# Graph network with edge-feature messages, window aggregation and residual output

A Trainium2 kernel in raw Bass, and a series of changes to it. Each change is traced through the code, then its result is given.

The vector engine takes `bn_stats` of every tile of `out_acc`, which the sync engine loads from `x_t` in the parts of `PARTS`; the scalar engine takes the square root of `var` into `std`, and `reciprocal` turns it into `rstd` for the normalisation. The normalised rows are transposed, encoded by a matmul and stored to `h_table`, while `out_acc` gathers the residual and each layer's output projection. In each layer the gpsimd queue gathers source rows, the tensor engine makes edge terms and sums messages through one-hot windows, and the vector engine adds the windows into `agg_t`. Two-step node matmuls then make the next `h`. Every engine runs its own block, and named semaphores with counted waits order all transfers between them and, outside the tensor engine, repeated writes within them.

## The inputs

The reference program's inputs, by name, type and shape:

~~~text
x: float32 [12500, 128]
src: int32 [212500]
dst: int32 [212500]
edge_attr_16: float32 [212500, 16]
L0_gnn_enc_w: float32 [128, 128]
L0_gnn_enc_b: float32 [128]
L0_gnn_edge_w: float32 [3, 16, 128]
L0_gnn_edge_b: float32 [3, 128]
L0_gnn_mlp_w1: float32 [3, 128, 256]
L0_gnn_mlp_b1: float32 [3, 256]
L0_gnn_mlp_w2: float32 [3, 256, 128]
L0_gnn_mlp_b2: float32 [3, 128]
L0_gnn_eps: float32 [3]
L0_gnn_out_w: float32 [512, 128]
L0_gnn_out_b: float32 [128]
~~~

## The kernel

This version passes the check below.

~~~python
import concourse.bass as bass
from concourse import mybir
from contextlib import ExitStack
P = 128
D = 128
KE = 16
WIN = 64
TG = 4
GC = 2
CB = 4
TC = TG * GC
GB = GC * CB
GR = 4
UNITS = (4, 3)
TB = sum(UNITS)
def gnn_kernel(nc, x_t, src_t, dst_t, dst_g, ea_t, enc_w, enc_b, edge_w, edge_b, w1, b1, w2, b2,
               eps, out_w, out_b, out):
    f32, i32 = mybir.dt.float32, mybir.dt.int32
    ALU, ACT, AX = mybir.AluOpType, mybir.ActivationFunctionType, mybir.AxisListType
    NT = x_t.shape[1] // D
    NP = NT * P
    NI = NT // TB
    NTE = src_t.shape[1]
    NB = NTE // (TC * CB)
    NCH = NB * CB
    NG = NCH * GC
    L = w1.shape[0]
    HC = w1.shape[2] // D
    UO = (0, UNITS[0])
    PARTS = (0, NI // 4, NI // 2, NI)
    assert NT % TB == 0 and NTE % (TC * CB) == 0 and NG <= P * GR and HC == 2 and NI % 2 == 0
    h_table = nc.dram_tensor("h_table", (2 * NP, D), f32).ap()
    src_l = nc.dram_tensor("src_l", (L, P, NTE), i32).ap()
    h_rows = h_table.rearrange("(t p) d -> p t d", p=P)
    spans_dram = nc.dram_tensor("spans", (2, NG), i32).ap()
    ctx = ExitStack()
    with ctx:
        def sb(name, shape, dt=f32):
            return ctx.enter_context(nc.sbuf_tensor(name, shape, dt))
        def sem(name):
            return ctx.enter_context(nc.semaphore(name))
        def sems(name, n):
            return [sem(f"{name}{i}") for i in range(n)]
        out_acc = sb("out_acc", [P, NT, D])
        agg_t = sb("agg_t", [P, NP + WIN])
        rows = sb("rows", [P, CB, TC, D])
        msg = [sb(f"msg{i}", [P, TG, D]) for i in range(2)]
        onehot = [sb(f"onehot{i}", [P, TG, WIN]) for i in range(2)]
        attr = [sb(f"attr{i}", [KE + 1, TC * P]) for i in range(CB)]
        idx = [sb(f"idx{i}", [P, TC], i32) for i in range(CB)]
        dst_rel = sb("dst_rel", [P, NTE])
        dst_far = sb("dst_far", [P, NTE])
        dst_i = sb("dst_i", [P, NTE], i32)
        dst_n = sb("dst_n", [NG // GR, GR, TG * P], i32)
        lo = sb("lo", [NG // GR, 2, GR])
        span = sb("span", [NG // GR, GR])
        spans_i = sb("spans_i", [NG // GR, 2, GR], i32)
        base_row = sb("base_row", [1, NG], i32)
        far_row = sb("far_row", [1, NG], i32)
        span_row = sb("span_row", [1, NG], i32)
        base_all = sb("base_all", [P, NG], i32)
        span_max = sb("span_max", [1, 1], i32)
        src_i = dst_far[:, :].bitcast(i32)
        later_lo = [sb(f"later_lo{i}", [1, NB]) for i in range(2)]
        ends_i = sb("ends_i", [1, NI], i32)
        ends = sb("ends", [1, NI])
        below = dst_n[0:1, :, :].rearrange("a g e -> a (g e)").bitcast(f32)[:, 0:NB * NI]\
            .rearrange("a (b i) -> a b i", i=NI)
        no_far = sb("no_far", [1, 1])
        stop_f = sb("stop_f", [1, NB])
        node_stop = sb("node_stop", [1, NB + 1], i32)
        extra = sb("extra", [1, 1], i32)
        iota_i = sb("iota_i", [P, WIN], i32)
        iota = sb("iota", [P, WIN])
        ident = sb("ident", [P, P])
        encw = sb("encw", [P, D])
        encb = sb("encb", [P, 1])
        edgew = sb("edgew", [KE + 1, L, D])
        w1s = sb("w1s", [P, HC * D])
        w2s = sb("w2s", [P, HC, D])
        b1s = sb("b1s", [P, L * HC])
        b2s = sb("b2s", [P, L])
        outw = sb("outw", [P, L + 1, D])
        outb = sb("outb", [P, D])
        eps1 = sb("eps1", [P, L + 1])
        lneps = sb("lneps", [P, 1])
        stats = sb("stats", [P, NT, 6])
        mean = sb("mean", [P, NT])
        dif = sb("dif", [P, NT])
        var = sb("var", [P, NT])
        vs = sb("vs", [P, NT])
        std = sb("std", [P, NT])
        rstd = sb("rstd", [P, NT])
        nmr = sb("nmr", [P, NT])
        hn = [sb(f"hn{u}", [P, n, D]) for u, n in enumerate(UNITS)]
        hid = [sb(f"hid{u}", [P, HC, n * P]) for u, n in enumerate(UNITS)]
        h_t = [sb(f"h_t{u}", [P, n * P]) for u, n in enumerate(UNITS)]
        h_n = [sb(f"h_n{u}", [P, n, D]) for u, n in enumerate(UNITS)]
        bank = [ctx.enter_context(nc.psum_tensor(f"bank{i}", [P, 512], f32)) for i in range(8)]
        e_ps, agg_ps = bank[0:2], bank[2:4]
        z_ps, h_ps = bank[4:6], bank[6:8]
        turn_ps, o0_ps = e_ps, agg_ps
        tr_ps, o_ps = z_ps, h_ps
        src_up = rows[:, :, :, :].rearrange("p q t d -> p (q t d)").bitcast(i32)[:, 0:NTE]
        s_par = sem("s_par")
        s_x = sems("s_x", len(PARTS) - 1)
        s_dst = sem("s_dst")
        s_dst_t = sem("s_dst_t")
        s_span = sem("s_span")
        s_sp_out = sem("s_sp_out")
        s_sp_in = sem("s_sp_in")
        s_const = sem("s_const")
        s_cpy = sem("s_cpy")
        s_ready = sem("s_ready")
        s_src = sem("s_src")
        s_src_up = sem("s_src_up")
        s_fill = sem("s_fill")
        s_src_out = sem("s_src_out")
        s_var = sem("s_var")
        s_std = sem("s_std")
        s_stats = sem("s_stats")
        s_norm = sem("s_norm")
        hn_ready = sems("hn_ready", 2)
        hn_turned = sems("hn_turned", 2)
        hn_moved = sems("hn_moved", 2)
        outb_added = sems("outb_added", 2)
        z_done = sems("z_done", 2)
        hid_ready = sems("hid_ready", 2)
        h_done = sems("h_done", 2)
        h_ready = sems("h_ready", 2)
        seeded = sems("seeded", 2)
        tr_done = sems("tr_done", 2)
        o_done = sems("o_done", 2)
        rows_ready = sems("rows_ready", 2)
        stored = sems("stored", 2)
        o_added = sems("o_added", 2)
        s_w = sem("s_w")
        idx_in = sems("idx_in", CB)
        attr_in = sems("attr_in", CB)
        gathered = [sems(f"gathered{q}_", GC) for q in range(CB)]
        e_done = sem("e_done")
        hot = sem("hot")
        summed = sem("summed")
        msg_ready = sem("msg_ready")
        agg_done = sem("agg_done")
        added = sem("added")
        agg_all = sem("agg_all")
        f_next, f_idx, f_attr, f_rows, f_got, f_e, f_hot, f_sum, f_msg, f_agg, f_add, f_shift = (
            sem(n) for n in ("f_next", "f_idx", "f_attr", "f_rows", "f_got", "f_e", "f_hot", "f_sum", "f_msg",
                             "f_agg", "f_add", "f_shift"))
        s_out = sem("s_out")
        s_passed = {eng.engine: sem(f"s_passed_{name}") for name, eng in (
            ("pool", nc.gpsimd), ("act", nc.scalar), ("pe", nc.tensor), ("dve", nc.vector))}
        N_PAR = 9
        block = ctx.enter_context(nc.Block())
        def take(eng, s, n):
            eng.wait_ge(s, n)
            eng.sem_clear(s)
        def wait_apart(eng, s, n):
            eng.wait_ge(s, n)
            eng.sem_inc(s_passed[eng.engine], 1)
        def load_extra(eng):
            eng.wait_ge(s_ready, 1)
            return eng.value_load(extra[0:1, 0:1], min_val=0, max_val=NP // WIN + 1)
        def far_passes(eng, n, one_pass, after=None):
            with eng.If(n > 0):
                with eng.Fori(0, n):
                    one_pass()
                if after:
                    after()
        def nodes_before(eng, b, node_body):
            first = eng.value_load(node_stop[0:1, bass.ds(b, 1)], min_val=0, max_val=NI)
            stop = eng.value_load(node_stop[0:1, bass.ds(b + 1, 1)], min_val=0, max_val=NI)
            with eng.If(first < stop):
                with eng.Fori(first, stop) as i:
                    node_body(i)
        def nodes_left(eng, node_body):
            first = eng.value_load(node_stop[0:1, NB:NB + 1], min_val=0, max_val=NI)
            with eng.If(first < NI):
                with eng.Fori(first, NI) as i:
                    node_body(i)
        @block.sync
        def _(sp):
            def load_x(part):
                t = slice(PARTS[part] * TB, PARTS[part + 1] * TB)
                sp.dma_start(out_acc[:, t, :], x_t[:, t.start * D:t.stop * D].rearrange("p (t d) -> p t d", d=D))\
                  .then_inc(s_x[part], 16)
            load_x(0)
            load_x(1)
            sp.dma_start(encw[:, :], enc_w).then_inc(s_par, 16)
            sp.dma_start(encb[:, :], enc_b).then_inc(s_par, 16)
            sp.dma_start(edgew[0:KE, :, :], edge_w.rearrange("l k n -> k l n")).then_inc(s_par, 16)
            sp.dma_start(edgew[KE:KE + 1, :, :], edge_b.rearrange("(a l) n -> a l n", a=1)).then_inc(s_par, 16)
            sp.dma_start(b1s[:, :], b1).then_inc(s_par, 16)
            sp.dma_start(b2s[:, :], b2).then_inc(s_par, 16)
            sp.dma_start(outw[:, :, :], out_w.rearrange("(l k) n -> k l n", k=D)).then_inc(s_par, 16)
            sp.dma_start(outb[:, :], out_b.partition_broadcast(P)).then_inc(s_par, 16)
            sp.dma_start(eps1[:, 0:L], eps.partition_broadcast(P)).then_inc(s_par, 16)
            load_x(2)
            sp.dma_start(dst_n[:, :, :], dst_g.rearrange("c (g e) -> c g e", g=GR)).then_inc(s_dst, 16)
            sp.dma_start(src_i, src_t).then_inc(s_src, 16)
            sp.dma_start(dst_i[:, :], dst_t).then_inc(s_dst_t, 16)
            for l in range(0, L, 2):
                sp.dma_start(src_l[l, :, :], src_t).then_inc(s_src_out, 16)
            sp.wait_ge(s_span, 1)
            for i in range(2):
                sp.dma_start(spans_dram[i, :].rearrange("(c g) -> c g", g=GR), spans_i[:, i, :])\
                  .then_inc(s_sp_out, 16)
            sp.wait_ge(s_sp_out, 32)
            sp.dma_start(base_row[:, :], spans_dram[0:1, :]).then_inc(s_sp_in, 16)
            sp.dma_start(far_row[:, :], spans_dram[0:1, :]).then_inc(s_sp_in, 16)
            sp.dma_start(span_row[:, :], spans_dram[1:2, :]).then_inc(s_sp_in, 16)
            sp.dma_start(base_all[:, :], spans_dram[0, :].partition_broadcast(P)).then_inc(s_sp_in, 16)
            sp.wait_ge(s_src_up, 1)
            for l in range(1, L, 2):
                sp.dma_start(src_l[l, :, :], src_up).then_inc(s_src_out, 16)
            with sp.Fori(0, NI) as i:
                for u, w in enumerate(UNITS):
                    sp.wait_ge(rows_ready[u], i + 2)
                    sp.dma_start(h_rows[:, bass.ds(i * TB + UO[u], w), :], h_n[u][:, :, :]).then_inc(stored[u], 16)
                sp.dma_start(h_rows[:, bass.ds(i * TB + NT, TB), :],
                             x_t[:, bass.ds(i * (TB * D), TB * D)].rearrange("p (t d) -> p t d", d=D))\
                  .then_inc(s_fill, 16)
            sp.wait_ge(s_const, CB)
            sp.wait_ge(s_src_out, 16 * L)
            with sp.Fori(0, L) as l:
                layer_src = src_l[bass.ds(l, 1), :, :].rearrange("a p t -> (a p) t")
                def far_pass():
                    with sp.Fori(0, NG) as g:
                        take(sp, f_next, 1)
                        sp.dma_start(idx[0][:, 0:TG], layer_src[:, bass.ds(g * TG, TG)]).then_inc(f_idx, 16)
                        sp.dma_start(attr[0][0:KE, 0:TG * P], ea_t[:, bass.ds(g * (TG * P), TG * P)])\
                          .then_inc(f_attr, 16)
                for u in range(2):
                    sp.wait_ge(h_ready[u], l * NI + (NI + 1))
                sp.dma_start(w1s[:, :], w1[bass.ds(l, 1), :, :].rearrange("a k n -> (a k) n")).then_inc(s_w, 16)
                sp.dma_start(w2s[:, :, :], w2[bass.ds(l, 1), :, :].rearrange("a (c p) n -> (a p) c n", p=D))\
                  .then_inc(s_w, 16)
                with sp.Fori(0, NB) as b:
                    n = l * NB + b
                    for q in range(CB):
                        c = b * CB + q
                        sp.wait_ge(summed, n * GB + (q + 1) * GC)
                        sp.dma_start(idx[q][:, :], layer_src[:, bass.ds(c * TC, TC)]).then_inc(idx_in[q], 16)
                        sp.dma_start(attr[q][0:KE, :], ea_t[:, bass.ds(c * (TC * P), TC * P)])\
                          .then_inc(attr_in[q], 16)
                far_passes(sp, load_extra(sp), far_pass)
            with sp.Fori(0, NI) as i:
                for u, w in enumerate(UNITS):
                    tile = i * TB + UO[u]
                    sp.wait_ge(o_added[u], i + (L * NI + 2))
                    sp.dma_start(out[:, bass.ds(tile * D, w * D)].rearrange("p (t d) -> p t d", d=D),
                                 out_acc[:, bass.ds(tile, w), :]).then_inc(s_out, 16)
            sp.wait_ge(s_out, 16 * 2 * NI)
        @block.gpsimd
        def _(g):
            for q in range(CB):
                g.memset(attr[q][:, :], 1.0).then_inc(s_const, 1)
            g.memset(ident[:, :], 0.0).then_inc(s_const, 1)
            g.iota(iota_i[:, :], pattern=[[1, WIN]], base=0, channel_multiplier=0).then_inc(s_const, 1)
            g.wait_ge(s_const, CB + 2)
            g.affine_select(out=ident[:, :], in_=ident[:, :], compare_op=ALU.not_equal, fill=1.0, base=0,
                            pattern=[[-1, P]], channel_multiplier=1).then_inc(s_const, 1)
            g.iota(ends_i[:, :], pattern=[[TB * P, NI]], base=TB * P, channel_multiplier=0).then_inc(s_const, 1)
            g.memset(node_stop[:, 0:1], 0.0).then_inc(s_const, 1)
            g.memset(agg_t[:, NP:NP + WIN], 0.0).then_inc(s_const, 1)
            g.memset(eps1[:, L:L + 1], 0.0).then_inc(s_const, 1)
            g.memset(lneps[:, :], 1e-5).then_inc(s_const, 1)
            for u in range(2):
                g.sem_inc(stored[u], 16)
            g.wait_ge(s_src, 16)
            g.tensor_scalar(src_up, src_i, float(NP), None, ALU.add).then_inc(s_src_up, 1)
            g.wait_ge(s_par, 16 * N_PAR)
            with g.Fori(0, NI) as i:
                for u, w in enumerate(UNITS):
                    acc = out_acc[:, bass.ds(i * TB + UO[u], w), :]
                    g.wait_ge(hn_ready[u], i + 1)
                    g.tensor_tensor(acc, acc, outb[:, :].unsqueeze(1).broadcast_to([P, w, D]), ALU.add)\
                     .then_inc(outb_added[u], 1)
            g.wait_ge(s_fill, 16 * NI)
            def gather(dst, index):
                return g.indirect_dma_start(dst, None, h_table, bass.IndirectOffsetOnAxis(ap=index, axis=0))
            def far_pass():
                with g.Fori(0, NG):
                    take(g, f_idx, 16)
                    for j in range(TG):
                        gather(rows[:, 0, j, :], idx[0][:, j:j + 1]).then_inc(f_rows, 16)
                    g.wait_ge(f_rows, 16 * TG)
                    g.inc_swdge_sem([f_rows], [16 * TG], mode="sub")
                    g.sem_inc(f_got, 1)
            with g.Fori(0, L) as l:
                for u in range(2):
                    g.wait_ge(stored[u], l * (NI * 16) + (NI + 1) * 16)
                g.sem_inc(s_passed[g.engine], 1)
                with g.Fori(0, NB) as b:
                    n = l * NB + b
                    for q in range(CB):
                        g.wait_ge(idx_in[q], n * 16 + 16)
                        wait_apart(g, msg_ready, n * GB + (q + 1) * GC)
                        for k in range(GC):
                            for j in range(TG):
                                t = k * TG + j
                                gather(rows[:, q, t, :], idx[q][:, t:t + 1]).then_inc(gathered[q][k], 16)
                far_passes(g, load_extra(g), far_pass)
        @block.scalar
        def _(act):
            act.sem_inc(msg_ready, GB)
            for u in range(2):
                act.sem_inc(hid_ready[u], HC)
                act.sem_inc(h_ready[u], 1)
            act.wait_ge(s_const, CB + 8)
            act.wait_ge(s_par, 16 * N_PAR)
            def store(u, i, n, ph):
                act.wait_ge(rows_ready[u], n + 2)
                act.dma_start(h_rows[:, bass.ds(ph % 2 * NT + i * TB + UO[u], UNITS[u]), :], h_n[u][:, :, :])\
                   .then_inc(stored[u], 16)
            def take_h(u, n, func, bias):
                act.wait_ge(h_done[u], n + 1)
                act.wait_ge(o_done[u], n + 1)
                wait_apart(act, seeded[u], n + 1)
                nc.scalar.activation(h_t[u][:, :], h_ps[u][:, 0:UNITS[u] * P], func, bias=bias)\
                  .then_inc(h_ready[u], 1)
            def normalise(i):
                for u, w in enumerate(UNITS):
                    act.wait_ge(hn_turned[u], i + 1)
                    for j in range(w):
                        t = i * TB + (UO[u] + j)
                        last = nc.scalar.activation(
                            hn[u][:, j:j + 1, :], out_acc[:, bass.ds(t, 1), :], ACT.Relu,
                            bias=nmr[:, bass.ds(t, 1)], scale=rstd[:, bass.ds(t, 1)])
                    last.then_inc(hn_ready[u], 1)
            def take_h0(i):
                for u in range(2):
                    take_h(u, i, ACT.Identity, encb[:, 0:1])
            act.wait_ge(s_var, 1)
            nc.scalar.activation(std[:, :], var[:, :], ACT.Sqrt, bias=lneps[:, 0:1]).then_inc(s_std, 1)
            act.wait_ge(s_norm, 1)
            normalise(0)
            with act.Fori(0, NI - 1) as i:
                normalise(i + 1)
                take_h0(i)
            take_h0(NI - 1)
            def far_pass():
                with act.Fori(0, NG):
                    take(act, f_sum, 1)
                    nc.scalar.activation(msg[0][:, :, :], rows[:, 0, 0:TG, :], ACT.Relu).then_inc(f_msg, 1)
            n_far = load_extra(act)
            with act.Fori(0, L) as l:
                def node_body(i):
                    n = l * NI + i
                    for u, w in enumerate(UNITS):
                        for c in range(HC):
                            wait_apart(act, z_done[u], n * HC + (c + 1))
                            nc.scalar.activation(hid[u][:, c, :], z_ps[c][:, 0:w * P], ACT.Relu,
                                                 bias=b1s[:, bass.ds(l * HC + c, 1)]).then_inc(hid_ready[u], 1)
                    for u in range(2):
                        take_h(u, n + NI, ACT.Relu, b2s[:, bass.ds(l, 1)])
                    for u in range(2):
                        store(u, i, n + NI, l + 1)
                with act.Fori(0, NB) as b:
                    nodes_before(act, b, node_body)
                    n = l * NB + b
                    for k in range(GB):
                        q, t = k // GC, k % GC * TG
                        act.wait_ge(summed, n * GB + (k + 1 + GB))
                        act.wait_ge(agg_done, n * GB + (k + 1))
                        nc.scalar.activation(msg[k % 2][:, :, :], rows[:, q, t:t + TG, :], ACT.Relu)\
                          .then_inc(msg_ready, 1)
                far_passes(act, n_far, far_pass)
                nodes_left(act, node_body)
            for u in range(2):
                act.wait_ge(stored[u], (L + 1) * NI * 16 + 16)
        @block.tensor
        def _(pe):
            pe.sem_inc(agg_done, 2)
            for u in range(2):
                pe.sem_inc(o_done[u], 1)
                pe.sem_inc(hn_turned[u], 1)
            pe.wait_ge(s_const, CB + 8)
            pe.wait_ge(s_par, 16 * N_PAR)
            def publish(n, ph, o_ps, wait_o):
                for u, w in enumerate(UNITS):
                    pe.wait_ge(h_ready[u], n + 2)
                    pe.wait_ge(rows_ready[u], n + 1)
                    for j in range(w):
                        last = nc.tensor.transpose(tr_ps[u][:, j * P:(j + 1) * P], h_t[u][:, j * P:(j + 1) * P],
                                                   ident[:, :])
                    last.then_inc(tr_done[u], 1)
                for u, w in enumerate(UNITS):
                    if wait_o:
                        pe.wait_ge(o_added[u], n + 1)
                    for j in range(w):
                        last = nc.tensor.matmul(o_ps[u][:, j * P:(j + 1) * P], h_t[u][:, j * P:(j + 1) * P],
                                                outw[:, bass.ds(ph, 1), :].rearrange("p a n -> p (a n)"),
                                                start=True, stop=True)
                    last.then_inc(o_done[u], 1)
            def turn(i):
                for u, w in enumerate(UNITS):
                    pe.wait_ge(hn_ready[u], i + 1)
                    pe.wait_ge(hn_moved[u], i + 1)
                    for j in range(w):
                        last = nc.tensor.transpose(turn_ps[u][:, j * P:(j + 1) * P], hn[u][:, j, :], ident[:, :])
                    last.then_inc(hn_turned[u], 1)
            def encode(i):
                for u, w in enumerate(UNITS):
                    pe.wait_ge(hn_moved[u], i + 2)
                    pe.wait_ge(h_ready[u], i + 1)
                    nc.tensor.matmul(h_ps[u][:, 0:w * P], encw[:, :], hid[u][:, 0, :], start=True, stop=True)\
                      .then_inc(h_done[u], 1)
            turn(0)
            with pe.Fori(0, NI - 1) as i:
                encode(i)
                turn(i + 1)
                publish(i, 0, o0_ps, True)
            encode(NI - 1)
            publish(NI - 1, 0, o0_ps, True)
            def edge_terms(dst, cols, l):
                for j in range(TG):
                    last = nc.tensor.matmul(dst[:, j * D:(j + 1) * D], cols[:, j * P:(j + 1) * P],
                                            edgew[:, bass.ds(l, 1), :].rearrange("p a n -> p (a n)"),
                                            start=True, stop=True)
                return last
            def window_sums(dst, m, hot_m):
                for j in range(TG):
                    last = nc.tensor.matmul(dst[:, 0:WIN], m[:, j, :], hot_m[:, j, :],
                                            start=(j == 0), stop=(j == TG - 1))
                return last
            n_far = load_extra(pe)
            with pe.Fori(0, L) as l:
                def far_pass():
                    with pe.Fori(0, NG):
                        take(pe, f_attr, 16)
                        edge_terms(e_ps[0], attr[0], l).then_inc(f_e, 1)
                        take(pe, f_hot, 1)
                        take(pe, f_msg, 1)
                        window_sums(agg_ps[0], msg[0], onehot[0]).then_inc(f_agg, 1)
                def node_body(i):
                    n = l * NI + i
                    for u, w in enumerate(UNITS):
                        cols = agg_t[:, bass.ds((i * TB + UO[u]) * P, w * P)]
                        for c in range(HC):
                            if u == 0:
                                pe.wait_ge(rows_ready[c], n + (NI + 1))
                            else:
                                pe.wait_ge(hid_ready[0], n * HC + (c + 1 + HC))
                            nc.tensor.matmul(z_ps[c][:, 0:w * P], w1s[:, c * D:(c + 1) * D], cols,
                                             start=True, stop=True).then_inc(z_done[u], 1)
                    for u, w in enumerate(UNITS):
                        pe.wait_ge(o_added[u], n + (NI + 1))
                        for c in range(HC):
                            pe.wait_ge(hid_ready[u], n * HC + (c + 1 + HC))
                            last = nc.tensor.matmul(h_ps[u][:, 0:w * P], w2s[:, c, :], hid[u][:, c, :],
                                                    start=(c == 0), stop=(c == HC - 1))
                        last.then_inc(h_done[u], 1)
                    publish(n + NI, l + 1, o_ps, False)
                def node_body_between(i, adds):
                    wait_apart(pe, added, adds)
                    node_body(i)
                wait_apart(pe, s_w, l * 32 + 32)
                with pe.Fori(0, NB) as b:
                    n = l * NB + b
                    nodes_before(pe, b, lambda i: node_body_between(i, n * GB + 2))
                    def sums(k):
                        pe.wait_ge(msg_ready, n * GB + (k + 1 + GB))
                        pe.wait_ge(hot, n * GB + (k + 1))
                        pe.wait_ge(added, n * GB + (k + 1))
                        window_sums(agg_ps[k % 2], msg[k % 2], onehot[k % 2]).then_inc(agg_done, 1)
                    for k in range(GB):
                        q, t = k // GC, k % GC * TG
                        if k % GC == 0:
                            wait_apart(pe, attr_in[q], n * 16 + 16)
                        wait_apart(pe, summed, n * GB + (k + GB - 1))
                        edge_terms(e_ps[k % 2], attr[q][:, t * P:(t + TG) * P], l).then_inc(e_done, 1)
                        if k:
                            sums(k - 1)
                    sums(GB - 1)
                far_passes(pe, n_far, far_pass)
                wait_apart(pe, agg_all, l + 1)
                nodes_left(pe, node_body)
        @block.vector
        def _(dve):
            dve.sem_inc(summed, GB)
            dve.sem_inc(added, 2)
            for u in range(2):
                dve.sem_inc(hn_moved[u], 1)
                dve.sem_inc(seeded[u], 1)
                dve.sem_inc(rows_ready[u], 1)
                dve.sem_inc(o_added[u], 1)
            v = nc.vector
            step = [0]
            def own(ins):
                step[0] += 1
                ins.then_inc(s_cpy, 1)
                dve.wait_ge(s_cpy, step[0])
            for part in range(len(PARTS) - 1):
                dve.wait_ge(s_x[part], 16)
                for t in range(PARTS[part] * TB, PARTS[part + 1] * TB):
                    v.bn_stats(stats[:, t, :], out_acc[:, t, :]).then_inc(s_stats, 1)
            dve.wait_ge(s_stats, NT)
            own(v.tensor_tensor(dif[:, :], stats[:, :, 1], stats[:, :, 4], ALU.subtract))
            own(v.tensor_tensor(dif[:, :], dif[:, :], dif[:, :], ALU.mult))
            own(v.tensor_tensor(vs[:, :], stats[:, :, 2], stats[:, :, 5], ALU.add))
            own(v.tensor_scalar(vs[:, :], vs[:, :], 1.0 / D, None, ALU.mult))
            v.scalar_tensor_tensor(out=var[:, :], in0=dif[:, :], scalar=0.25, in1=vs[:, :], op0=ALU.mult,
                                   op1=ALU.add).then_inc(s_var, 1)
            own(v.tensor_tensor(mean[:, :], stats[:, :, 1], stats[:, :, 4], ALU.add))
            dve.wait_ge(s_std, 1)
            own(v.reciprocal(rstd[:, :], std[:, :]))
            v.scalar_tensor_tensor(out=nmr[:, :], in0=mean[:, :], scalar=-0.5, in1=rstd[:, :], op0=ALU.mult,
                                   op1=ALU.mult).then_inc(s_norm, 1)
            def publish(i, n, ph, o_ps, first=False):
                for u, w in enumerate(UNITS):
                    dve.wait_ge(tr_done[u], n + 1)
                    dve.wait_ge(stored[u], n * 16 + 16)
                    v.tensor_copy(h_n[u][:, :, :], tr_ps[u][:, 0:w * P].rearrange("p (t d) -> p t d", d=D))\
                     .then_inc(rows_ready[u], 1)
                for u, w in enumerate(UNITS):
                    v.tensor_scalar(agg_t[:, bass.ds((i * TB + UO[u]) * P, w * P)], h_t[u][:, :],
                                    eps1[:, bass.ds(ph, 1)], None, ALU.mult).then_inc(seeded[u], 1)
                for u, w in enumerate(UNITS):
                    dve.wait_ge(o_done[u], n + 2)
                    if first:
                        dve.wait_ge(outb_added[u], n + 1)
                    acc = out_acc[:, bass.ds(i * TB + UO[u], w), :]
                    v.tensor_tensor(acc, o_ps[u][:, 0:w * P].rearrange("p (t d) -> p t d", d=D), acc, ALU.add)\
                     .then_inc(o_added[u], 1)
            def move_turned(i):
                for u, w in enumerate(UNITS):
                    dve.wait_ge(hn_turned[u], i + 2)
                    v.tensor_copy(hid[u][:, 0, :], turn_ps[u][:, 0:w * P]).then_inc(hn_moved[u], 1)
            dve.wait_ge(s_dst, 16)
            v.tensor_reduce(lo[:, 0, :], dst_n[:, :, :], AX.X, ALU.min).then_inc(s_cpy, 1)
            move_turned(0)
            v.tensor_reduce(lo[:, 1, :], dst_n[:, :, :], AX.X, ALU.max).then_inc(s_cpy, 1)
            step[0] += 2
            dve.wait_ge(s_cpy, step[0])
            own(v.tensor_tensor(span[:, :], lo[:, 1, :], lo[:, 0, :], ALU.subtract))
            own(v.tensor_copy(spans_i[:, 0, :], lo[:, 0, :]))
            v.tensor_copy(spans_i[:, 1, :], span[:, :]).then_inc(s_span, 1)
            dve.wait_ge(s_const, CB + 8)
            dve.wait_ge(s_par, 16 * N_PAR)
            own(v.tensor_scalar(eps1[:, :], eps1[:, :], 1.0, None, ALU.add))
            with dve.Fori(0, NI - 1) as i:
                move_turned(i + 1)
                publish(i, i, 0, o0_ps, first=True)
            publish(NI - 1, NI - 1, 0, o0_ps, first=True)
            own(v.tensor_copy(iota[:, :], iota_i[:, :]))
            own(v.tensor_copy(ends[:, :], ends_i[:, :]))
            dve.wait_ge(s_sp_in, 64)
            dve.wait_ge(s_dst_t, 16)
            own(v.tensor_tensor(dst_rel[:, :].rearrange("p (g t) -> p g t", t=TG),
                                dst_i[:, :].rearrange("p (g t) -> p g t", t=TG),
                                base_all[:, :].unsqueeze(2).broadcast_to([P, NG, TG]), ALU.subtract))
            own(v.tensor_copy(dst_far[:, :], dst_rel[:, :]))
            own(v.tensor_reduce(span_max[:, :], span_row[:, :], AX.X, ALU.max))
            own(v.tensor_single_scalar(extra[:, :], span_max[:, :], WIN.bit_length() - 1, ALU.arith_shift_right))
            cur = 0
            own(v.tensor_reduce(later_lo[cur][:, :], base_row[:, :].rearrange("a (b g) -> a b g", g=GB), AX.X, ALU.min))
            reach = 1
            while reach < NB:
                own(v.tensor_tensor(later_lo[1 - cur][:, 0:NB - reach], later_lo[cur][:, 0:NB - reach],
                                    later_lo[cur][:, reach:NB], ALU.min))
                own(v.tensor_copy(later_lo[1 - cur][:, NB - reach:NB], later_lo[cur][:, NB - reach:NB]))
                cur, reach = 1 - cur, 2 * reach
            own(v.tensor_tensor(below, later_lo[cur][:, :].unsqueeze(2).broadcast_to([1, NB, NI]),
                                ends[:, :].unsqueeze(1).broadcast_to([1, NB, NI]), ALU.is_ge))
            own(v.tensor_reduce(stop_f[:, :], below, AX.X, ALU.add))
            own(v.tensor_scalar(no_far[:, :], extra[:, :], 0.0, None, ALU.is_equal))
            own(v.tensor_scalar(node_stop[:, 1:NB + 1], stop_f[:, :], no_far[:, 0:1], None, ALU.mult))
            dve.sem_inc(s_ready, 1)
            def one_hot(dst, rel, g):
                return v.tensor_tensor(dst[:, :, :], iota[:, :].unsqueeze(1).broadcast_to([P, TG, WIN]),
                                       rel[:, bass.ds(g * TG, TG)].unsqueeze(2).broadcast_to([P, TG, WIN]),
                                       ALU.is_equal)
            def load_base(table, g):
                return dve.value_load(table[0:1, bass.ds(g, 1)], min_val=0, max_val=NP)
            def add_window(base, ps):
                cols = agg_t[:, bass.ds(base, WIN)]
                return v.tensor_tensor(cols, ps[:, 0:WIN], cols, ALU.add)
            def far_pass():
                v.tensor_scalar(dst_far[:, :], dst_far[:, :], float(WIN), None, ALU.subtract).then_inc(f_shift, 1)
                v.tensor_scalar(far_row[:, :], far_row[:, :], float(WIN), float(NP), ALU.add, ALU.min)\
                 .then_inc(f_shift, 1)
                take(dve, f_shift, 2)
                with dve.Fori(0, NG) as g:
                    dve.sem_inc(f_next, 1)
                    one_hot(onehot[0], dst_far, g).then_inc(f_hot, 1)
                    take(dve, f_e, 1)
                    take(dve, f_got, 1)
                    v.tensor_tensor(rows[:, 0, 0:TG, :], e_ps[0][:, :].rearrange("p (t d) -> p t d", d=D),
                                    rows[:, 0, 0:TG, :], ALU.add).then_inc(f_sum, 1)
                    base = load_base(far_row, g)
                    take(dve, f_agg, 1)
                    add_window(base, agg_ps[0]).then_inc(f_add, 1)
                    take(dve, f_add, 1)
            def windows_back():
                v.tensor_copy(dst_far[:, :], dst_rel[:, :]).then_inc(f_shift, 1)
                v.tensor_copy(far_row[:, :], base_row[:, :]).then_inc(f_shift, 1)
                take(dve, f_shift, 2)
            n_far = load_extra(dve)
            with dve.Fori(0, L) as l:
                for u in range(2):
                    wait_apart(dve, seeded[u], l * NI + (NI + 1))
                def node_body(i):
                    publish(i, l * NI + i + NI, l + 1, o_ps)
                with dve.Fori(0, NB) as b:
                    nodes_before(dve, b, node_body)
                    n = l * NB + b
                    def accumulate(k):
                        base = load_base(base_row, b * GB + k)
                        dve.wait_ge(agg_done, n * GB + (k + 3))
                        dve.wait_ge(added, n * GB + (k + 2))
                        add_window(base, agg_ps[k % 2]).then_inc(added, 1)
                    for k in range(GB):
                        q, t = k // GC, k % GC * TG
                        dve.wait_ge(agg_done, n * GB + (k + 1))
                        one_hot(onehot[k % 2], dst_rel, b * GB + k).then_inc(hot, 1)
                        dve.wait_ge(e_done, n * GB + (k + 1))
                        dve.wait_ge(gathered[q][k % GC], n * (16 * TG) + 16 * TG)
                        part = rows[:, q, t:t + TG, :]
                        v.tensor_tensor(part, e_ps[k % 2][:, :].rearrange("p (t d) -> p t d", d=D), part, ALU.add)\
                         .then_inc(summed, 1)
                        if k:
                            accumulate(k - 1)
                    accumulate(GB - 1)
                wait_apart(dve, added, l * NG + (NG + 2))
                far_passes(dve, n_far, far_pass, windows_back)
                dve.sem_inc(agg_all, 1)
                nodes_left(dve, node_body)
def _layout(a, tiles_up_to):
    import numpy as np
    n = a.shape[0]
    rows = -(-n // (P * tiles_up_to)) * P * tiles_up_to
    padded = np.zeros((rows, *a.shape[1:]), a.dtype)
    padded[:n] = a
    return np.ascontiguousarray(np.moveaxis(padded.reshape(-1, P, *a.shape[1:]), 0, 1)).reshape(P, -1)
def kernel(x, src, dst, edge_attr_16, L0_gnn_enc_w, L0_gnn_enc_b, L0_gnn_edge_w, L0_gnn_edge_b, L0_gnn_mlp_w1,
           L0_gnn_mlp_b1, L0_gnn_mlp_w2, L0_gnn_mlp_b2, L0_gnn_eps, L0_gnn_out_w, L0_gnn_out_b):
    import numpy as np
    import concourse.bacc as bacc
    from concourse.bass_utils import run_bass_kernel_spmd
    x, src, dst, ea = (np.asarray(a) for a in (x, src, dst, edge_attr_16))
    n, e = x.shape[0], src.shape[0]
    ep = -(-e // (P * TC * CB)) * P * TC * CB
    dst_p = np.full(ep, n, dst.dtype)
    dst_p[:e] = dst
    ea_p = np.zeros((KE, ep), ea.dtype)
    ea_p[:, :e] = ea.T
    arrays = {
        "x_t": _layout(x, TB),
        "src_t": _layout(src, TC * CB),
        "dst_t": _layout(dst_p, TC * CB),
        "dst_g": dst_p.reshape(-1, P * TG * GR),
        "ea_t": ea_p,
        "enc_w": np.asarray(L0_gnn_enc_w),
        "enc_b": np.asarray(L0_gnn_enc_b).reshape(D, 1),
        "edge_w": np.asarray(L0_gnn_edge_w),
        "edge_b": np.asarray(L0_gnn_edge_b),
        "w1": np.asarray(L0_gnn_mlp_w1),
        "b1": np.ascontiguousarray(np.asarray(L0_gnn_mlp_b1).reshape(-1, D).T),
        "w2": np.asarray(L0_gnn_mlp_w2),
        "b2": np.ascontiguousarray(np.asarray(L0_gnn_mlp_b2).T),
        "eps": np.asarray(L0_gnn_eps),
        "out_w": np.asarray(L0_gnn_out_w),
        "out_b": np.asarray(L0_gnn_out_b),
    }
    nc = bacc.Bacc("TRN2", target_bir_lowering=False, num_devices=1)
    args = {k: nc.dram_tensor(k, a.shape, mybir.dt.from_np(a.dtype), kind="ExternalInput").ap()
            for k, a in arrays.items()}
    args["out"] = nc.dram_tensor("out", arrays["x_t"].shape, mybir.dt.float32, kind="ExternalOutput").ap()
    gnn_kernel(nc, **args)
    r = run_bass_kernel_spmd(nc, [arrays], core_ids=[0])
    got = r.results[0]["out"].reshape(P, -1, D)
    return np.moveaxis(got, 1, 0).reshape(-1, D)[:n]
~~~

## The check

Each version is built for the chip and then run in the instruction-level simulator with its race detector on. The run must end, and the outputs must be finite and agree with the reference within bounds. A version can fail by a data race (a PSUM bank conflict among them), a semaphore race, a deadlock, NaN or inf, wrong values, a read of memory that it has not written, or a refusal by the build. The simulator fills memory that was never written with NaN and refuses most reads of bytes that still belong to an earlier tile.

## Change 1, to the kernel above

~~~diff
--- before.py
+++ after.py
@@ -27,7 +27,7 @@
     L = w1.shape[0]
     HC = w1.shape[2] // D
     UO = (0, UNITS[0])
-    PARTS = (0, NI // 4, NI // 2, NI)
+    PARTS = (*range(0, NI, 2), NI)
     assert NT % TB == 0 and NTE % (TC * CB) == 0 and NG <= P * GR and HC == 2 and NI % 2 == 0
     h_table = nc.dram_tensor("h_table", (2 * NP, D), f32).ap()
     src_l = nc.dram_tensor("src_l", (L, P, NTE), i32).ap()
@@ -84,6 +84,7 @@
         outb = sb("outb", [P, D])
         eps1 = sb("eps1", [P, L + 1])
         lneps = sb("lneps", [P, 1])
+        first_root = sb("first_root", [P, 1])
         stats = sb("stats", [P, NT, 6])
         mean = sb("mean", [P, NT])
         dif = sb("dif", [P, NT])
@@ -181,12 +182,10 @@
                     node_body(i)
         @block.sync
         def _(sp):
-            def load_x(part):
+            for part in range(len(PARTS) - 1):
                 t = slice(PARTS[part] * TB, PARTS[part + 1] * TB)
                 sp.dma_start(out_acc[:, t, :], x_t[:, t.start * D:t.stop * D].rearrange("p (t d) -> p t d", d=D))\
                   .then_inc(s_x[part], 16)
-            load_x(0)
-            load_x(1)
             sp.dma_start(encw[:, :], enc_w).then_inc(s_par, 16)
             sp.dma_start(encb[:, :], enc_b).then_inc(s_par, 16)
             sp.dma_start(edgew[0:KE, :, :], edge_w.rearrange("l k n -> k l n")).then_inc(s_par, 16)
@@ -196,7 +195,6 @@
             sp.dma_start(outw[:, :, :], out_w.rearrange("(l k) n -> k l n", k=D)).then_inc(s_par, 16)
             sp.dma_start(outb[:, :], out_b.partition_broadcast(P)).then_inc(s_par, 16)
             sp.dma_start(eps1[:, 0:L], eps.partition_broadcast(P)).then_inc(s_par, 16)
-            load_x(2)
             sp.dma_start(dst_n[:, :, :], dst_g.rearrange("c (g e) -> c g e", g=GR)).then_inc(s_dst, 16)
             sp.dma_start(src_i, src_t).then_inc(s_src, 16)
             sp.dma_start(dst_i[:, :], dst_t).then_inc(s_dst_t, 16)
@@ -309,6 +307,7 @@
                 act.sem_inc(hid_ready[u], HC)
                 act.sem_inc(h_ready[u], 1)
             act.wait_ge(s_const, CB + 8)
+            nc.scalar.activation(first_root[:, :], lneps[:, :], ACT.Sqrt, bias=lneps[:, 0:1])
             act.wait_ge(s_par, 16 * N_PAR)
             def store(u, i, n, ph):
                 act.wait_ge(rows_ready[u], n + 2)
~~~

The change divides the `x_t` load into parts of two iterations, issues every part before the parameter loads, and adds an early `Sqrt` activation from `lneps` into a new buffer, `first_root`. Two things are to be checked: whether the parts in `PARTS` cover every tile of `out_acc` with a semaphore in `s_x` for each, and whether `lneps` is written before the early activation reads it.

`PARTS = (*range(0, NI, 2), NI)` lists the even numbers below `NI` and then `NI`. The assert requires `NI % 2 == 0`, so neighbouring entries differ by 2: there are `NI // 2` parts of 2 × 7 = 14 tiles, and together they name each of the `NT` tiles once. `s_x = sems("s_x", len(PARTS) - 1)` gives each part a semaphore, and the sync loop and the vector loop both run over `range(len(PARTS) - 1)`. One load of 16 meets each `dve.wait_ge(s_x[part], 16)`. The coverage holds, and the sync engine's first wait, on `s_span`, stands after all these loads.

The gpsimd block raises `s_const` by one for each of four `attr` memsets and for `ident`, `iota_i`, `affine_select`, `ends_i`, `node_stop`, `agg_t`, `eps1` and `lneps`. That is 12, and `act.wait_ge(s_const, CB + 8)` asks for 12, so the `lneps` memset has completed before the early `Sqrt` reads it. Its output, `first_root`, is a buffer of its own, apart from `std`.

Verdict: it passes the check.

Result: the version passed the check.

## Change 2, on top of change 1

~~~diff
--- before.py
+++ after.py
@@ -27,7 +27,7 @@
     L = w1.shape[0]
     HC = w1.shape[2] // D
     UO = (0, UNITS[0])
-    PARTS = (*range(0, NI, 2), NI)
+    PARTS = (0, NI // 4, NI // 2, NI)
     assert NT % TB == 0 and NTE % (TC * CB) == 0 and NG <= P * GR and HC == 2 and NI % 2 == 0
     h_table = nc.dram_tensor("h_table", (2 * NP, D), f32).ap()
     src_l = nc.dram_tensor("src_l", (L, P, NTE), i32).ap()
@@ -84,7 +84,6 @@
         outb = sb("outb", [P, D])
         eps1 = sb("eps1", [P, L + 1])
         lneps = sb("lneps", [P, 1])
-        first_root = sb("first_root", [P, 1])
         stats = sb("stats", [P, NT, 6])
         mean = sb("mean", [P, NT])
         dif = sb("dif", [P, NT])
@@ -307,7 +306,6 @@
                 act.sem_inc(hid_ready[u], HC)
                 act.sem_inc(h_ready[u], 1)
             act.wait_ge(s_const, CB + 8)
-            nc.scalar.activation(first_root[:, :], lneps[:, :], ACT.Sqrt, bias=lneps[:, 0:1])
             act.wait_ge(s_par, 16 * N_PAR)
             def store(u, i, n, ph):
                 act.wait_ge(rows_ready[u], n + 2)
~~~

The change returns `PARTS` to its three uneven parts and removes `first_root` with its early `Sqrt` activation, while one loop still issues all the `x_t` loads ahead of the parameter loads. Two things are to be checked: whether each wait on `s_x[part]` covers the tiles that `bn_stats` then reads, and whether the remaining `Sqrt` into `std` is ordered after the writes of `var` and `lneps`.

`PARTS = (0, NI // 4, NI // 2, NI)` has four entries, so `len(PARTS) - 1` is 3 and `s_x` holds three semaphores. The sync loop issues parts 0, 1 and 2, each over `PARTS[part] * TB` to `PARTS[part + 1] * TB`. The vector loop forms the same two bounds for `bn_stats` after `dve.wait_ge(s_x[part], 16)`. Each semaphore serves one load, and the Trainium skill's page "DMA: Bandwidth & Descriptors" says that the full 16 means all data landed. The parts meet end to end from 0 to `NI`, so every tile read lies under its own wait.

`var` is written by the `scalar_tensor_tensor` that carries `.then_inc(s_var, 1)`, and `act.wait_ge(s_var, 1)` stands in front of the `Sqrt` into `std`. `lneps` is the last of 12 gpsimd increments of `s_const`, and `act.wait_ge(s_const, CB + 8)` asks for 12. Both operands are therefore complete. The removed activation carried no increment, so every other count still meets its wait.

Verdict: it passes the check.

Result: the version passed the check.

## Change 3, to the kernel above

~~~diff
--- before.py
+++ after.py
@@ -27,7 +27,7 @@
     L = w1.shape[0]
     HC = w1.shape[2] // D
     UO = (0, UNITS[0])
-    PARTS = (0, NI // 4, NI // 2, NI)
+    PARTS = (0, min(2, NI // 2 - 1), NI // 2, NI)
     assert NT % TB == 0 and NTE % (TC * CB) == 0 and NG <= P * GR and HC == 2 and NI % 2 == 0
     h_table = nc.dram_tensor("h_table", (2 * NP, D), f32).ap()
     src_l = nc.dram_tensor("src_l", (L, P, NTE), i32).ap()
~~~

The change moves the first inner boundary of `PARTS` from `NI // 4` to `min(2, NI // 2 - 1)` and leaves the other boundaries in place. Two things are to be checked: whether the boundaries rise so that every part holds tiles for the checked `NI`, and whether each `load_x` call fills the tiles that `bn_stats` reads after the wait on the matching `s_x[part]`.

The assert keeps `NI` even. At `NI` = 2 the new entry is min(2, 0) = 0 and at `NI` = 4 it is min(2, 1) = 1, which are the values of `NI // 4` there, so `PARTS` is unchanged in those cases. From `NI` = 6 on, `NI // 2 - 1` is at least 2 and the entry is 2. There 0 < 2 < `NI // 2` < `NI`, and the three parts hold 14, (`NI // 2` − 2) × 7 and `NI // 2` × 7 tiles. So from `NI` = 4 on the boundaries rise and each part holds tiles; at `NI` = 2 the first part is empty, as it was before the change.

The tuple still has four entries, so `s_x` has three semaphores, and `load_x(0)`, `load_x(1)` and `load_x(2)` raise one each by 16. `load_x` slices from `PARTS[part] * TB` to `PARTS[part + 1] * TB`, and the `bn_stats` loop takes the same range after `dve.wait_ge(s_x[part], 16)`. `load_x(2)` comes behind the parameter loads, where the sync engine has no wait before it. Each read is covered, and `s_stats` still reaches `NT`.

Verdict: it passes the check.

Result: the version passed the check.

## Change 4, on top of change 1

~~~diff
--- before.py
+++ after.py
@@ -307,7 +307,7 @@
                 act.sem_inc(hid_ready[u], HC)
                 act.sem_inc(h_ready[u], 1)
             act.wait_ge(s_const, CB + 8)
-            nc.scalar.activation(first_root[:, :], lneps[:, :], ACT.Sqrt, bias=lneps[:, 0:1])
+            nc.scalar.activation(std[:, 0:1], lneps[:, :], ACT.Sqrt, bias=lneps[:, 0:1])
             act.wait_ge(s_par, 16 * N_PAR)
             def store(u, i, n, ph):
                 act.wait_ge(rows_ready[u], n + 2)
~~~

The change sends the early `Sqrt` activation's result to `std[:, 0:1]` instead of `first_root`, with no semaphore increment on it. Two things are to be checked: whether the early write of `std[:, 0:1]` is ordered before the later `Sqrt` that writes all of `std`, and whether the wait on `s_std` before `reciprocal` covers every write of the bytes that it reads.

On the scalar engine the early activation writes `std[:, 0:1]`. Then come `act.wait_ge(s_par, 16 * N_PAR)`, `act.wait_ge(s_var, 1)` and the `Sqrt` that writes `std[:, :]`, column 0 included. `s_par` is raised by nine sync loads that stand behind no wait. `s_var` is raised by the vector engine, whose waits up to there are on `s_x`, `s_stats` and its own `s_cpy`. Neither count follows from the early activation finishing, and that activation raises nothing.

The Trainium skill's page "PSUM — Partial Sum Buffer" calls the ScalarE queue strict FIFO; that orders the two starts and does not say that the first write has landed. The two writes of column 0 are unordered under the race detector.

`dve.wait_ge(s_std, 1)` takes its single increment from the full `Sqrt`, so it covers that write of all `NT` columns. `reciprocal` stands behind this same activation, so the clash over `std` is met before it reads: a data race at the second `Sqrt`.

Verdict: it fails with a data race.

Result: the version failed with a data race.

~~~text
RaceCondition: Single-core race (core 0)
WRITE(std) without proper synchronization with prior op WRITE(std) which is Activation instruction #1, but this WRITE is only synchronized with Activation instructions through #0.
Prior Instruction I-549 : ACT Activation wait:S[s_const]>=12 out=[dt.float32@std_set:[[98, 128], [1, 1]]] in=[dt.float32@lneps_set:[[1, 128], [1, 1]], dt.float32@lneps_set:[[1, 128], [1, 1]], 1, 0] func=ActivationFunctionType.Sqrt 
Current Instruction I-552 : ACT Activation wait:S[s_var]>=1 out=[dt.float32@std_set:[[98, 128], [1, 98]]] in=[dt.float32@var_set:[[98, 128], [1, 98]], dt.float32@lneps_set:[[1, 128], [1, 1]], 1, 0] func=ActivationFunctionType.Sqrt  update:S[s_std]++1
~~~
